# A change to a kernel

A Trainium2 kernel in Tile. Each change is traced through the code before it is run; then its result is given, and at the end why.

## The kernel

This version passes the check below. Lines that stand in the diff are not repeated here, as marked.

~~~python
from contextlib import ExitStack
import concourse.bass as bass
import concourse.tile as tile
from concourse import mybir
from concourse.masks import make_identity
from concourse._compat import with_exitstack
F32 = mybir.dt.float32
FR = mybir.dt.float32r
AF = mybir.ActivationFunctionType
ALU = mybir.AluOpType
ET = mybir.EngineType
AX = mybir.AxisListType
PSUM = bass.MemoryType.PSUM
X_A11, X_A12, X_A22, X_S1, X_S2, X_S3, X_S4 = range(7)
W_B11, W_B22, W_B21, W_T1, W_T2, W_T3, W_T4 = range(7)
PROD = {
    1: (X_A11, W_B11),
    2: (X_A12, W_B21),
    3: (X_S4, W_B22),
    4: (X_A22, W_T4),
    5: (X_S1, W_T1),
    6: (X_S2, W_T2),
    7: (X_S3, W_T3),
}
@with_exitstack
def kernel_body(
    ctx: ExitStack,
    tc: tile.TileContext,
    x: bass.AP,
    cx: bass.AP,
    Wq: bass.AP,
    bq: bass.AP,
    Wk: bass.AP,
    bk: bass.AP,
    Wv: bass.AP,
    bv: bass.AP,
    w_router: bass.AP,
    w_gating: bass.AP,
    w_gate: bass.AP,
    w_up: bass.AP,
    w_down: bass.AP,
    out: bass.AP,
):
    nc = tc.nc
    P = 128
    B, TQ, D = x.shape
    TK = cx.shape[1]
    E, _, FF = w_gate.shape
    KC = D // P
    NJ = FF // (2 * P)
    NT = B * TQ
    KT = 125
    NK = TK // KT
    G = 4
    GT = G * TQ
    NH = 2
    HT = NT // NH
    HB = B // NH
    N = HT // 2
    NTT = HT // P
    SCALE = 1.0 / 16.0
    EPS = 1e-5
    out_f = out.rearrange("b t d -> (b t) d")
    cpool = ctx.enter_context(tc.tile_pool(name="const", bufs=1))
    fpool = ctx.enter_context(tc.tile_pool(name="ffn", bufs=2))
    apool = ctx.enter_context(tc.tile_pool(name="attn", bufs=2))
    spool = ctx.enter_context(tc.tile_pool(name="small", bufs=3))
    pspool = ctx.enter_context(tc.tile_pool(name="ps", bufs=1, space=PSUM))
    def f(t):
        return t.bitcast(F32)
    def psum(tag, name):
        return pspool.tile([P, 512], F32, tag=tag, name=name)
    TAGS_ALL = ["a", "A", "B", "C", "D0", "D1", "D2", "D3"]
    tags = {"list": TAGS_ALL, "n": 0}
    def psa(shape, name):
        t = psum(tags["list"][tags["n"] % len(tags["list"])], name)
        tags["n"] += 1
        n = 1
        for s in shape[1:]:
            n *= s
        v = t[: shape[0], :n]
        if len(shape) == 3:
            v = v.rearrange("p (a b) -> p a b", a=shape[1])
        return v
    ident = cpool.tile([P, P], F32, name="ident")
    make_identity(nc, ident)
    nhalf = cpool.tile([P, G], F32, name="nhalf")
    nc.vector.memset(nhalf, -0.5)
    xs_hi = [cpool.tile([P, N], FR, name=f"xs_hi{i}") for i in range(7)]
    xs_lo = [cpool.tile([P, N], FR, name=f"xs_lo{i}") for i in range(7)]
    x1T = cpool.tile([P, KC, HT], F32, name="x1T")
    acc = [cpool.tile([P, D], F32, name=f"acc{t}") for t in range(NT // P)]
    cw = cpool.tile([P, NT // P, E], F32, name="cw")
    wv_sb = cpool.tile([P, KC, D], F32, name="wv_sb")
    m_sb = cpool.tile([P, KC, D], F32, name="m_sb")
    r_sb = cpool.tile([P, KC], F32, name="r_sb")
    bv_b = cpool.tile([P, D], F32, name="bv_b")
    v_b = cpool.tile([P, D], F32, name="v_b")
    bqk_b = cpool.tile([P, 1], F32, name="bqk_b")
    wr = cpool.tile([P, KC, 2 * E], F32, name="wr")
    xg = {}
    ctxs = {}
    def load_x(g):
# ... lines 104 to 129 stand in the diff
                for i in range(KC):
# ... lines 131 to 140 stand in the diff
                nc.tensor.matmul(
# ... lines 142 to 148 stand in the diff
                nc.tensor.matmul(
                    ps[:, i : i + 1], wT[:, 1, j, i * P : (i + 1) * P], bb[:, 0, j : j + 1],
# ... lines 151 to 158 stand in the diff
                ps[:, :D], bkb[:, j, :], wT[:, 0, j, :], start=(j == 0), stop=(j == KC - 1)
            )
        nc.vector.tensor_copy(v_b, ps[:, :D])
        ps = psa([P, 1], "ps_bqk")
        for j in range(KC):
            nc.tensor.matmul(
# ... lines 165 to 215 stand in the diff
                    ps, m_sb[:, k, m * P : (m + 1) * P], xnT[:, k, :],
# ... lines 217 to 269 stand in the diff
            for c in range(NK):
                nc.tensor.matmul(
                    ps[:, k, :], ct[:, c, k * P : (k + 1) * P], pT[:, c, :],
# ... lines 273 to 282 stand in the diff
        )
        t0 = b * TQ
        while t0 < (b + 1) * TQ:
            tt, p0 = divmod(t0, P)
# ... lines 287 to 344 stand in the diff
        nc.vector.reduce_sum(ps_, pr, axis=AX.X)
        nc.vector.tensor_scalar_add(ps_, ps_, 1e-9)
        nc.vector.reciprocal(ps_, ps_)
        nc.vector.tensor_mul(
            cw[:, h * NTT : (h + 1) * NTT, :], pr, ps_.unsqueeze(2).to_broadcast([P, NTT, E])
        )
    steps = [(h, e, j, m) for h in range(NH) for e in range(E) for j in range(NJ) for m in range(2)]
    wts = {}
    wds = {}
    raws = {}
    def load_raw(n):
        if n >= len(steps) or n in raws:
            return
        h, e, j, m = steps[n]
        src = (w_gate, w_up)[m]
        fs = slice(2 * j * P, (2 * j + 2) * P)
        raw = fpool.tile([P, 4, P], F32, tag="raw", name=f"raw{n}", bufs=4)
        nc.sync.dma_start(
            raw.rearrange("p (k s) f -> p k (s f)", k=KC),
            src[e, :, fs].rearrange("(k p) f -> p k f", p=P),
        )
        rd = None
        if m == 1:
            rd = fpool.tile([P, 2, D], F32, tag="rawd", name=f"rawd{n}", bufs=2)
            nc.sync.dma_start(rd, w_down[e, fs, :].rearrange("(s p) d -> p s d", p=P))
        raws[n] = (raw, rd)
    def load_t(n):
        if n >= len(steps):
            return
        load_raw(n)
        raw = raws[n][0]
        b12, b11, b22, b21 = (raw[:, i, :] for i in range(4))
        tt = fpool.tile([P, 4, P], F32, tag="tt", name=f"tt{n}", bufs=2)
        t1, t2, t3, t4 = (tt[:, i, :] for i in range(4))
        nc.gpsimd.tensor_sub(t1, b12, b11)
        nc.gpsimd.tensor_sub(t3, b22, b12)
        nc.gpsimd.tensor_sub(t2, b22, t1)
        nc.gpsimd.tensor_sub(t4, b21, t2)
        hi = fpool.tile([P, 7, P], FR, tag="whi", name=f"whi{n}", bufs=3)
        lo = fpool.tile([P, 7, P], FR, tag="wlo", name=f"wlo{n}", bufs=3)
        wts[n] = (hi, lo)
        tts[n] = tt
    def wparts(n):
        return ((slice(0, 3), raws[n][0][:, 1:4]), (slice(3, 7), tts[n]))
    def load_hi(n, part):
        if n < len(steps):
            d, w = wparts(n)[part]
            nc.scalar.copy(wts[n][0][:, d], w)
    def load_lo(n):
        if n < len(steps) and n not in ready:
            ready.add(n)
            for d, w in wparts(n):
                nc.gpsimd.tensor_sub(wts[n][1][:, d], w, f(wts[n][0][:, d]))
    ready = set()
    tts = {}
    def load_d(n):
        rd = raws[n][1]
        dhi = fpool.tile([P, 2, D], FR, tag="dhi", name=f"dhi{n}", bufs=2)
        dlo = fpool.tile([P, 2, D], FR, tag="dlo", name=f"dlo{n}", bufs=2)
        nc.scalar.copy(dhi, rd)
        nc.gpsimd.tensor_sub(dlo, rd, f(dhi))
        wds[n] = (dhi, dlo)
    PASSES = ((0, 0), (0, 1), (1, 0))
    downs = []
    banks = {}
    done = {}
    def down_group():
        n, h, e, fi, t, hs, first, last = downs.pop(0)
        if (h, e) not in banks:
            banks[(h, e)] = {}
        bk_ = banks[(h, e)]
        opening = t // 2 not in bk_
        if opening:
            bk_[t // 2] = psum(f"D{t // 2}", f"pd{h}_{e}_{t // 2}")
        pd = bk_[t // 2][:, (t % 2) * D : (t % 2 + 1) * D]
        for s, (a, w) in enumerate(PASSES):
            nc.tensor.matmul(
                pd, hs[a][:, t * P : (t + 1) * P], wds[n][w][:, fi, :],
                start=(opening and s == 0), stop=(last and s == 2), skip_group_check=True,
            )
        if last:
            done.setdefault(t // 2, []).append((h, e, t, pd))
    def gather(bank):
        if len(done.get(bank, ())) < min(2, NTT - 2 * bank):
            return
        for h, e, t, pd in done.pop(bank):
            tt = h * NTT + t
            nc.vector.scalar_tensor_tensor(
                acc[tt], pd, cw[:, tt, e : e + 1], acc[tt], op0=ALU.mult, op1=ALU.add
            )
            if e == E - 1:
                nc.sync.dma_start(out_f[tt * P : (tt + 1) * P, :], acc[tt])
    def prod(n, ps, i, start, stop):
        xi, wi = PROD[i]
        for s, (w, a) in enumerate(PASSES):
            nc.tensor.matmul(
                ps, wts[n][w][:, wi, :], (xs_hi, xs_lo)[a][xi],
# ... lines 442 to 457 stand in the diff
    def finish(*names):
# ... lines 459 to 465 stand in the diff
        load_t(n + 2)
        load_lo(n + 1)
        if up:
            hid = [
                (
                    fpool.tile([P, HT], FR, tag="hhi", name=f"hhi{n}_{F}", bufs=4),
                    fpool.tile([P, HT], FR, tag="hlo", name=f"hlo{n}_{F}", bufs=4),
# ... lines 473 to 553 stand in the diff
            order += [(0, t) for t in T_OF[1]] + [(0, 3)]
            order += [(1, t) for t in T_OF[0]] + [(1, 3)]
            seen = set()
            for F, t in order:
# ... lines 558 to 613 stand in the diff
            gather(bank)
_INS = [
    "x", "ctx_1024", "L0_xattn_Wq", "L0_xattn_bq", "L0_xattn_Wk", "L0_xattn_bk", "L0_xattn_Wv",
    "L0_xattn_bv", "L0_ffn_w_router", "L0_ffn_w_gating", "L0_ffn_w_gate", "L0_ffn_w_up",
    "L0_ffn_w_down",
]
_OUTS = [((16, 112, 256), "float32")]
def kernel(**inputs):
    import numpy as _np
    import concourse.bacc as _bacc
    import concourse.tile as _tile
    from concourse import mybir as _mybir
    from concourse.bass_utils import run_bass_kernel_spmd as _run
    nc = _bacc.Bacc("TRN2", target_bir_lowering=False, num_devices=1)
    arrays, args = {}, []
    for name in _INS:
        a = _np.ascontiguousarray(inputs[name])
        arrays[f"in_{name}_dram"] = a
        args.append(
            nc.dram_tensor(
                f"in_{name}_dram", a.shape, _mybir.dt.from_np(a.dtype), kind="ExternalInput"
            ).ap()
        )
    for i, (shape, dtype) in enumerate(_OUTS):
        dt = _mybir.dt.from_np(_np.dtype(dtype))
        args.append(nc.dram_tensor(f"out_{i}_dram", shape, dt, kind="ExternalOutput").ap())
    with _tile.TileContext(nc) as tc:
        kernel_body(tc, *args)
    r = _run(nc, [arrays], core_ids=[0])
    got = tuple(r.results[0][f"out_{i}_dram"] for i in range(len(_OUTS)))
    return got[0]
~~~

## The check

Each version is built for the chip and then run in the instruction-level simulator with its race detector on. The run must end, and the outputs must be finite and agree with the reference within bounds. A version can fail by a data race, a semaphore race, a deadlock, NaN or inf, wrong values, a read of memory that it has not written, or a refusal by the build. The simulator fills memory that was never written with NaN and refuses most reads of bytes that still belong to an earlier tile. Tile gives a tile its slot at its first write; tiles of one tag take their slots in the order in which the code first writes them, while other ready work may be reordered; a deadlock over slots is found when the kernel is built. The race detector takes semaphore waits and drains, with what follows from them, as order. Queue order serves between TensorE's matmuls and transposes, except in the row-tile case below; on another engine it does not order a compute instruction's write after an earlier compute instruction's read, whatever the distance. It also counts as data races, when nothing orders them, two engines on one PSUM bank and 32-partition quadrant, reads included; two matmuls from different row tiles of one tiling mode into one bank and quadrant; and two Pool instructions in which different Q7 cores both read or both write the same 16 partitions, the cores being counted from each operand's start partition. A wait on an engine's compute instruction covers its earlier compute instructions. Most reads of SBUF or PSUM bytes last written under another tensor's name are refused, padding included.

## Change 1, to the kernel above

~~~diff
--- before.py
+++ after.py
@@ -104,26 +104,25 @@
         t = apool.tile([TQ, G, D], F32, tag="xg", name=f"xg{g}")
         nc.sync.dma_start(t, x[g * G : (g + 1) * G].rearrange("b t d -> t b d"))
         xg[g] = t
-    def load_ctx(b):
-        t = apool.tile([KT, NK, D], F32, tag="ctx", name=f"ctx{b}", bufs=3)
+    def load_ctx(b, pool=apool, tag="ctx", bufs=2):
+        t = pool.tile([KT, NK, D], F32, tag=tag, name=f"ctx{b}", bufs=bufs)
         nc.sync.dma_start(t, cx[b].rearrange("(c p) d -> p c d", p=KT))
         ctxs[b] = t
-    def setup():
-        load_x(0)
-        wn = fpool.tile([P, 2, KC, D], F32, tag="hhi", name="wn", bufs=4)
-        wT = fpool.tile([P, 2, KC, D], F32, tag="hlo", name="wT", bufs=4)
+    wn = fpool.tile([P, 2, KC, D], F32, tag="hhi", name="wn", bufs=4)
+    wT = fpool.tile([P, 2, KC, D], F32, tag="hlo", name="wT", bufs=4)
+    bb = spool.tile([P, 2, KC], F32, tag="bb", name="bb", bufs=1)
+    bkb = cpool.tile([P, KC, P], F32, name="bkb")
+    def load_weights():
         nc.scalar.dma_start(wn[:, 0], Wq.rearrange("(c p) d -> p c d", p=P))
         nc.scalar.dma_start(wn[:, 1], Wk.rearrange("(c p) d -> p c d", p=P))
-        bb = spool.tile([P, 2, KC], F32, tag="bb", name="bb", bufs=1)
         with nc.allow_non_contiguous_dma(reason="bias columns"):
             nc.scalar.dma_start(bb[:, 0], bq.rearrange("(c p) -> p c", p=P))
             nc.scalar.dma_start(bb[:, 1], bk.rearrange("(c p) -> p c", p=P))
-        load_ctx(0)
-        load_ctx(1)
         nc.scalar.dma_start(bv_b, bv.rearrange("(o d) -> o d", o=1).to_broadcast([P, D]))
         nc.scalar.dma_start(wv_sb, Wv.rearrange("(c p) d -> p c d", p=P))
         nc.scalar.dma_start(wr[:, :, :E], w_router.rearrange("(c p) e -> p c e", p=P))
         nc.scalar.dma_start(wr[:, :, E:], w_gating.rearrange("(c p) e -> p c e", p=P))
+    def turn_weights():
         for s in range(2):
             for j in range(KC):
                 ps = psa([P, D], f"ps_w{s}{j}")
@@ -131,10 +130,8 @@
                     nc.tensor.transpose(
                         ps[:, i * P : (i + 1) * P], wn[:, s, i, j * P : (j + 1) * P], ident
                     )
-                if j == 0:
-                    nc.vector.tensor_copy(wT[:, s, j, :], ps)
-                else:
-                    nc.scalar.copy(wT[:, s, j, :], ps)
+                nc.scalar.copy(wT[:, s, j, :], ps)
+    def join_weights():
         for i in range(KC):
             ps = psa([P, D], f"ps_m{i}")
             for j in range(KC):
@@ -142,7 +139,9 @@
                     ps, wT[:, 0, j, i * P : (i + 1) * P], wT[:, 1, j, :],
                     start=(j == 0), stop=(j == KC - 1),
                 )
-            nc.vector.tensor_copy(m_sb[:, i, :], ps)
+            nc.scalar.copy(m_sb[:, i, :], ps)
+    def join_biases():
+        nc.vector.tensor_copy(bkb, bb[:, 1, :].unsqueeze(2).to_broadcast([P, KC, P]))
         ps = psa([P, KC], "ps_r")
         for i in range(KC):
             for j in range(KC):
@@ -151,8 +150,6 @@
                     start=(j == 0), stop=(j == KC - 1),
                 )
         nc.vector.tensor_copy(r_sb, ps)
-        bkb = apool.tile([P, KC, P], F32, tag="junk", name="bkb", bufs=1)
-        nc.vector.tensor_copy(bkb, bb[:, 1, :].unsqueeze(2).to_broadcast([P, KC, P]))
         ps = psa([P, D + 1], "ps_vb")
         for j in range(KC):
             nc.tensor.matmul(
@@ -165,51 +162,49 @@
                 ps, bkb[:, j, :], bb[:, 0, j : j + 1], start=(j == 0), stop=(j == KC - 1)
             )
         nc.vector.tensor_copy(bqk_b, ps)
-    def layernorm_stats(src, n, nm):
-        st = spool.tile([TQ, n, nc.vector.BN_STATS_DIM], F32, tag=f"st{n}", name=f"st{nm}")
-        mv = spool.tile([TQ, n, nc.vector.BN_AGGR_DIM], F32, tag=f"mv{n}", name=f"mv{nm}")
-        for i in range(n):
-            nc.vector.bn_stats(st[:, i, :], src(i))
-            nc.vector.bn_aggr(mv[:, i, :], st[:, i, :])
-        rs = spool.tile([TQ, n], F32, tag=f"rs{n}", name=f"rs{nm}")
-        nc.vector.tensor_scalar_add(rs, mv[:, :, 1], EPS)
-        nc.gpsimd.tensor_tensor(rs, rs, nhalf[:TQ, :n], op=ALU.pow)
-        return mv, rs
     qkT = {}
     cs = {}
     def attn_group(g):
-        if g + 1 < B // G:
-            load_x(g + 1)
         xt = xg[g]
-        mv, rs = layernorm_stats(lambda i: xt[:, i, :], G, f"a{g}")
+        st = spool.tile([TQ, G, nc.vector.BN_STATS_DIM], F32, tag="st4", name=f"sta{g}", bufs=2)
+        mv = spool.tile([TQ, G, nc.vector.BN_AGGR_DIM], F32, tag="mv4", name=f"mva{g}", bufs=2)
+        rs = spool.tile([TQ, G], F32, tag="rs4", name=f"rsa{g}", bufs=2)
+        for i in range(G):
+            if i % 2 == 0:
+                yield "rest", 1
+            nc.vector.bn_stats(st[:, i, :], xt[:, i, :])
+            nc.vector.bn_aggr(mv[:, i, :], st[:, i, :])
+        nc.vector.tensor_scalar_add(rs, mv[:, :, 1], EPS)
+        nc.gpsimd.tensor_tensor(rs, rs, nhalf[:TQ, :G], op=ALU.pow)
         xn = apool.tile([TQ, G, D], F32, tag="xn", name=f"xn{g}", bufs=1)
         for i in range(G):
+            if i % 2 == 0:
+                yield "rest", 1
             nc.vector.tensor_scalar(
                 xn[:, i, :], xt[:, i, :], mv[:, i, 0:1], rs[:, i : i + 1],
                 op0=ALU.subtract, op1=ALU.mult,
             )
+            nc.gpsimd.tensor_add(xt[:, i, :], xt[:, i, :], bv_b[:TQ])
         xnT = apool.tile([P, KC, GT], F32, tag="xnT", name=f"xnT{g}", bufs=1)
+        c = spool.tile([TQ, G], F32, tag="c", name=f"c{g}", bufs=2)
+        junk = apool.tile([TQ, D], F32, tag="junk", name=f"junk{g}", bufs=1)
         for k in range(KC):
-            yield
+            yield "end", 0
             ps = psa([P, GT], f"ps_xT{g}_{k}")
             for i in range(G):
                 nc.tensor.transpose(
                     ps[:, i * TQ : (i + 1) * TQ], xn[:, i, k * P : (k + 1) * P], ident[:TQ, :TQ]
                 )
             nc.scalar.copy(xnT[:, k, :], ps)
-        c = spool.tile([TQ, G], F32, tag="c", name=f"c{g}", bufs=2)
-        junk = apool.tile([TQ, D], F32, tag="junk", name=f"junk{g}", bufs=1)
-        for i in range(G):
-            nc.vector.tensor_tensor_reduce(
-                out=junk, in0=xn[:, i, :], in1=v_b[:TQ], scale=1.0, scalar=0.0,
-                op0=ALU.mult, op1=ALU.add, accum_out=c[:, i : i + 1],
-            )
-            nc.gpsimd.tensor_add(xt[:, i, :], xt[:, i, :], bv_b[:TQ])
+            for i in range(2 * k, 2 * k + 2):
+                nc.vector.tensor_tensor_reduce(
+                    out=junk, in0=xn[:, i, :], in1=v_b[:TQ], scale=1.0, scalar=0.0,
+                    op0=ALU.mult, op1=ALU.add, accum_out=c[:, i : i + 1],
+                )
         nc.vector.tensor_scalar(c, c, bqk_b[:TQ], None, op0=ALU.add)
-        cs[g] = c
         qk = apool.tile([P, KC, GT], F32, tag="qkT", name=f"qkT{g}")
         for m in range(KC):
-            yield
+            yield "end", 0
             ps = psa([P, GT], f"ps_qk{g}_{m}")
             for k in range(KC):
                 nc.tensor.matmul(
@@ -217,53 +212,53 @@
                     start=(k == 0), stop=(k == KC - 1),
                 )
             nc.scalar.activation(qk[:, m, :], ps, AF.Identity, bias=r_sb[:, m : m + 1])
+        cs[g] = c
         qkT[g] = qk
-    def attn_batch(b):
+    def attn_batch(b, spread):
         g, i = divmod(b, G)
-        for bb in (b + 1, b + 2):
-            if bb < B and bb not in ctxs:
-                load_ctx(bb)
         ct = ctxs[b]
         ctT = apool.tile([P, KC, TK], F32, tag="ctT", name=f"ctT{b}")
         for k in range(KC):
-            yield
+            yield "mid", k
             ps = psa([P, TK], f"ps_cT{b}_{k}")
             for c in range(NK):
                 nc.tensor.transpose(
                     ps[:, c * KT : (c + 1) * KT], ct[:, c, k * P : (k + 1) * P], ident[:KT, :KT]
                 )
-            if k == 0:
+            if k == 0 or spread:
                 nc.scalar.copy(ctT[:, k, :], ps)
             else:
                 nc.vector.tensor_copy(ctT[:, k, :], ps)
-        yield
-        while g not in qkT:
-            yield
+        yield "end", 1
         sc = psa([TQ, TK], f"ps_s{b}")
         for k in range(KC):
             nc.tensor.matmul(
                 sc, qkT[g][:, k, i * TQ : (i + 1) * TQ], ctT[:, k, :],
                 start=(k == 0), stop=(k == KC - 1),
             )
+        if spread:
+            yield "head", 0
         mx = spool.tile([TQ, 1], F32, tag="mx", name=f"mx{b}")
         nc.vector.reduce_max(mx, sc, axis=AX.X)
         cb = cs[g][:, i : i + 1]
         nc.vector.tensor_scalar(mx, mx, cb, None, op0=ALU.add)
         nb = spool.tile([TQ, 1], F32, tag="nb", name=f"nb{b}")
         nc.vector.tensor_scalar(nb, cb, mx, SCALE, op0=ALU.subtract, op1=ALU.mult)
-        yield
+        yield "act", 0
         p = apool.tile([TQ, TK], F32, tag="p", name=f"p{b}")
         l = spool.tile([TQ, 1], F32, tag="l", name=f"l{b}")
         nc.scalar.activation(p, sc, AF.Exp, bias=nb, scale=SCALE, accum_out=l)
-        yield
+        yield "end", 0
         pT = apool.tile([KT, NK, TQ], F32, tag="pT", name=f"pT{b}")
         ps = psa([KT, NK, TQ], f"ps_pT{b}")
         for c in range(NK):
             nc.tensor.transpose(ps[:, c, :], p[:, c * KT : (c + 1) * KT], ident[:TQ, :TQ])
-        nc.vector.tensor_copy(pT, ps)
+        if spread:
+            yield "act", 1
+        nc.scalar.copy(pT, ps)
         rl = spool.tile([TQ, 1], F32, tag="rl", name=f"rl{b}")
         nc.vector.reciprocal(rl, l)
-        yield
+        yield "mid", 1
         aT = apool.tile([P, KC, TQ], F32, tag="aT", name=f"aT{b}", bufs=1)
         ps = psa([P, KC, TQ], f"ps_aT{b}")
         for k in range(KC):
@@ -273,10 +268,12 @@
                     start=(c == 0), stop=(c == NK - 1),
                 )
         nc.scalar.copy(aT, ps)
-        yield
+        yield "mid", 0
         po = psa([TQ, D], f"ps_o{b}")
         for k in range(KC):
             nc.tensor.matmul(po, aT[:, k, :], wv_sb[:, k, :], start=(k == 0), stop=(k == KC - 1))
+        if spread:
+            yield "tail", 0
         x1 = apool.tile([TQ, D], F32, tag="x1", name=f"x1_{b}", bufs=2)
         nc.vector.scalar_tensor_tensor(
             x1, po, rl, xg[g][:, i, :], op0=ALU.mult, op1=ALU.add
@@ -287,58 +284,54 @@
             n = min(P - p0, (b + 1) * TQ - t0)
             nc.sync.dma_start(acc[tt][p0 : p0 + n, :], x1[t0 - b * TQ : t0 - b * TQ + n, :])
             t0 += n
-        mv, rs = layernorm_stats(lambda _: x1, 1, f"b{b}")
+        st = spool.tile([TQ, nc.vector.BN_STATS_DIM], F32, tag="st1", name=f"stb{b}")
+        mv = spool.tile([TQ, nc.vector.BN_AGGR_DIM], F32, tag="mv1", name=f"mvb{b}")
+        nc.vector.bn_stats(st, x1)
+        nc.vector.bn_aggr(mv, st)
+        rs = spool.tile([TQ, 1], F32, tag="rs1", name=f"rsb{b}")
+        nc.vector.tensor_scalar_add(rs, mv[:, 1:2], EPS)
+        nc.gpsimd.tensor_tensor(rs, rs, nhalf[:TQ, :1], op=ALU.pow)
+        yield "rest", 1
         x1n = apool.tile([TQ, D], F32, tag="x1n", name=f"x1n{b}", bufs=1)
-        nc.vector.tensor_scalar(
-            x1n, x1, mv[:, 0, 0:1], rs, op0=ALU.subtract, op1=ALU.mult
-        )
-        yield
+        nc.vector.tensor_scalar(x1n, x1, mv[:, 0:1], rs, op0=ALU.subtract, op1=ALU.mult)
+        yield "mid", 1
         ps = psa([P, KC, TQ], f"ps_x1T{b}")
         for k in range(KC):
             nc.tensor.transpose(ps[:, k, :], x1n[:, k * P : (k + 1) * P], ident[:TQ, :TQ])
         cols = slice((b % HB) * TQ, (b % HB + 1) * TQ)
         nc.scalar.copy(x1T[:, :, cols], ps)
-    def pieces(c0, c1):
-        n = c1 - c0
-        a11, a12 = (x1T[:, k, c0:c1] for k in range(KC))
-        a21, a22 = (x1T[:, k, N + c0 : N + c1] for k in range(KC))
-        s = [
-            fpool.tile([P, N], F32, tag="s", name=f"sx{c0}_{i}", bufs=10)[:, :n] for i in range(4)
-        ]
-        nc.vector.tensor_add(s[0], a21, a22)
-        nc.gpsimd.tensor_sub(s[2], a11, a21)
-        nc.vector.tensor_sub(s[1], s[0], a11)
-        nc.vector.tensor_sub(s[3], a12, s[1])
-        src = (a11, a12, a22, s[0], s[1], s[2], s[3])
-        for i in (0, 4, 3, 1, 5, 2, 6):
-            nc.scalar.copy(xs_hi[i][:, c0:c1], src[i])
-            eng = nc.vector if i in (0, 3, 1, 6) else nc.gpsimd
-            eng.tensor_sub(xs_lo[i][:, c0:c1], src[i], f(xs_hi[i][:, c0:c1]))
-    def route(h):
-        lgT = apool.tile([2 * E, HT], F32, tag="xnT", name=f"lgT{h}", bufs=1)
-        for s in range(2):
-            ps = psa([2 * E, N], f"ps_lg{h}_{s}")
-            for k in range(KC):
-                nc.tensor.matmul(
-                    ps, wr[:, k, :], x1T[:, k, s * N : (s + 1) * N],
-                    start=(k == 0), stop=(k == KC - 1),
-                )
-            nc.scalar.copy(lgT[:, s * N : (s + 1) * N], ps)
-        yield
-        ps = psa([P, NTT, 2 * E], f"ps_lgt{h}")
-        for j in range(NTT):
-            nc.tensor.transpose(ps[:, j, :], lgT[:, j * P : (j + 1) * P], ident[: 2 * E, : 2 * E])
+    def blocks_of_x(c0, c1):
+        return [x1T[:, k, s * N + c0 : s * N + c1] for s in range(2) for k in range(KC)]
+    def split_x(i, src, c0, c1, eng):
+        nc.scalar.copy(xs_hi[i][:, c0:c1], src)
+        eng.tensor_sub(xs_lo[i][:, c0:c1], src, f(xs_hi[i][:, c0:c1]))
+    def logits(h, ps, j):
+        for k in range(KC):
+            nc.tensor.matmul(
+                ps[:, j, :], x1T[:, k, j * P : (j + 1) * P], wr[:, k, :],
+                start=(k == 0), stop=(k == KC - 1),
+            )
+    def route(h, ps=None):
+        if ps is None:
+            yield "mid", None
+            ps = psa([P, NTT, 2 * E], f"ps_lg{h}")
+            for j in range(NTT):
+                logits(h, ps, j)
+        yield "rest", 1
         lg = spool.tile([P, NTT, 2, E], F32, tag="lg", name=f"lg{h}", bufs=1)
         nc.vector.tensor_copy(lg, ps.rearrange("p j (s e) -> p j s e", s=2))
         mx = spool.tile([P, NTT, 2], F32, tag="lmx", name=f"lmx{h}", bufs=1)
         nc.vector.reduce_max(mx, lg, axis=AX.X)
         nc.vector.tensor_sub(lg, lg, mx.unsqueeze(3).to_broadcast([P, NTT, 2, E]))
+        yield "act", 0
         nc.scalar.activation(lg[:, :, 0, :], lg[:, :, 0, :], AF.Exp)
         nc.scalar.activation(lg[:, :, 1, :], lg[:, :, 1, :], AF.Exp, scale=10.0)
+        yield "rest", 1
         sm = spool.tile([P, NTT, 2], F32, tag="lsm", name=f"lsm{h}", bufs=1)
         nc.vector.reduce_sum(sm, lg, axis=AX.X)
         nc.vector.reciprocal(sm, sm)
         nc.vector.tensor_mul(lg, lg, sm.unsqueeze(3).to_broadcast([P, NTT, 2, E]))
+        yield "rest", 1
         pr = spool.tile([P, NTT, E], F32, tag="lpr", name=f"lpr{h}", bufs=1)
         nc.vector.tensor_mul(pr, lg[:, :, 0, :], lg[:, :, 1, :])
         ps_ = spool.tile([P, NTT], F32, tag="lps", name=f"lps{h}", bufs=1)
@@ -442,16 +435,20 @@
                 start=(start and s == 0), stop=(stop and s == 2), skip_group_check=True,
             )
     KEEP = 6
-    AHEAD = 2
+    def unwritten(d):
+        n, _, _, fi, t = d[:5]
+        halves = ((0,), (0, 1), (1,))[(t > 2) + (t > 3)]
+        return n == newest[0] and any(f"hlo{T}{1 - fi}" in carry for T in halves)
+    newest = [None]
     def fill(k):
         for _ in range(k):
-            if len(downs) > KEEP:
+            if len(downs) > KEEP and not unwritten(downs[0]):
                 down_group()
     sg = {}
     def tmp(tag, n, bufs=1):
         return fpool.tile([P, N], F32, tag=tag, name=f"{tag}_{n}", bufs=bufs)
     def silu(n, blk, src):
-        s = tmp("s", f"{n}s", 10) if blk == (0, 0) else src
+        s = tmp("s", f"{n}s", 11) if blk == (0, 0) else src
         nc.scalar.activation(s, src, AF.Silu)
         sg[blk] = s
     carry = {}
@@ -459,7 +456,31 @@
         for name in names:
             if name in carry:
                 carry.pop(name)()
-    def step(n):
+    def parts(hid, blk):
+        T, F = blk
+        return [t[:, T * N : (T + 1) * N] for t in hid[F]]
+    def keep_hidden(hid, blk):
+        hi, lo = parts(hid, blk)
+        s = sg[blk]
+        nc.scalar.copy(hi, s)
+        carry["hlo%d%d" % blk] = lambda: nc.vector.tensor_sub(lo, s, f(hi))
+    def put_off(hid, blk, src):
+        s = sg[blk]
+        hi, lo = parts(hid, blk)
+        carry["hf%d%d" % blk] = lambda: nc.vector.tensor_mul(s, s, src)
+        carry["hhi%d%d" % blk] = lambda: nc.scalar.copy(hi, s)
+        carry["hlo%d%d" % blk] = lambda: nc.vector.tensor_sub(lo, s, f(hi))
+    waiting = []
+    def offer(place, kind):
+        for it in waiting:
+            if it[1][0] == place and it[1][1] in (kind, None):
+                it[1] = next(it[0], None)
+                if it[1] is None:
+                    waiting.remove(it)
+                return
+    def background(gen):
+        waiting.append([gen, next(gen)])
+    def step(n, new_x=None):
         h, e, j, m = steps[n]
         up = m == 1
         load_raw(n + 3)
@@ -473,81 +494,77 @@
                 )
                 for F in range(2)
             ]
-        def part(i, blk):
-            T, F = blk
-            return hid[F][i][:, T * N : (T + 1) * N]
-        def hf(blk, src):
-            nc.vector.tensor_mul(sg[blk], sg[blk], src)
-        def hhi(blk):
-            nc.scalar.copy(part(0, blk), sg[blk])
-        def hlo(blk, s=None):
-            nc.vector.tensor_sub(part(1, blk), sg[blk] if s is None else s, f(part(0, blk)))
+        def product(ps, i, start, stop):
+            prod(n, ps, i, start, stop)
+            if new_x:
+                new_x(i)
         pa, pb, pc = (psum(t, f"p{t}{n}")[:, :N] for t in "ABC")
         finish("hf10", "hf01")
         if up:
+            finish("hlo11")
             gather(1)
-        prod(n, pa, 1, True, False)
+        offer("head", m)
+        product(pa, 1, True, False)
         v1 = tmp("v1", n, 2)
         nc.scalar.copy(v1, pa)
         finish("silu01", "hhi10", "hhi01")
-        prod(n, pb, 6, True, False)
-        w16 = tmp("s", f"{n}w", 10)
+        offer("act", m)
+        product(pb, 6, True, False)
+        w16 = tmp("s", f"{n}w", 11)
         nc.vector.tensor_add(w16, v1, pb)
-        finish("hlo11", "hlo10")
         if up:
+            finish("hlo10")
+            offer("rest", m)
             gather(2)
+        else:
+            finish("hlo00", "hlo01")
         load_hi(n + 2, 0)
-        prod(n, pc, 5, True, False)
+        product(pc, 5, True, False)
         fill(1)
-        prod(n, pa, 2, False, True)
+        product(pa, 2, False, True)
         if up:
-            hf((0, 0), pa)
+            nc.vector.tensor_mul(sg[(0, 0)], sg[(0, 0)], pa)
             load_hi(n + 2, 1)
             load_d(n)
         else:
             silu(n, (0, 0), pa)
             gather(3)
             load_hi(n + 2, 1)
-        prod(n, pb, 7, False, False)
-        u3 = tmp("s", f"{n}u", 10)
+        product(pb, 7, False, False)
+        u3 = tmp("s", f"{n}u", 11)
         nc.vector.tensor_add(u3, v1, pb)
         c22 = u3
         nc.vector.tensor_add(c22, u3, pc)
+        fill(2)
+        offer("mid", m)
+        fill(1)
         if up:
-            hhi((0, 0))
-            hlo((0, 0))
-        fill(2)
-        background()
-        fill(1)
-        if not up:
+            keep_hidden(hid, (0, 0))
+        else:
             gather(0)
             silu(n, (1, 1), c22)
-        prod(n, pb, 4, False, True)
-        c21 = tmp("s", f"{n}c", 10)
+        product(pb, 4, False, True)
+        c21 = tmp("s", f"{n}c", 11)
         nc.vector.tensor_add(c21, v1, pb)
         if up:
-            hf((1, 1), c22)
-            hhi((1, 1))
+            nc.vector.tensor_mul(sg[(1, 1)], sg[(1, 1)], c22)
+            keep_hidden(hid, (1, 1))
         else:
             silu(n, (1, 0), c21)
-            finish("hlo01")
+            offer("tail", m)
         fill(2)
-        prod(n, pc, 3, False, True)
+        product(pc, 3, False, True)
         c12 = w16
         nc.vector.tensor_add(c12, w16, pc)
         fill(1)
+        offer("end", m)
         if up:
-            b11, b10, b01 = sg[(1, 1)], sg[(1, 0)], sg[(0, 1)]
-            def mul_hi(blk, s, src):
-                carry["hf%d%d" % blk] = lambda: nc.vector.tensor_mul(s, s, src)
-                carry["hhi%d%d" % blk] = lambda: nc.scalar.copy(part(0, blk), s)
-                carry["hlo%d%d" % blk] = lambda: hlo(blk, s)
-            mul_hi((1, 0), b10, c21)
-            mul_hi((0, 1), b01, c12)
-            carry["hlo11"] = lambda: hlo((1, 1), b11)
+            for blk, src in (((1, 0), c21), ((0, 1), c12)):
+                put_off(hid, blk, src)
         else:
             carry["silu01"] = lambda: silu(n, (0, 1), c12)
-        if m == 1:
+        if up:
+            newest[0] = n
             T_OF = (range(0, 3), range(4, NTT), range(3, 4))
             order = [(0, t) for t in T_OF[0]]
             order += [(1, t) for t in T_OF[1]]
@@ -558,56 +575,130 @@
                 last = j == NJ - 1 and t in seen
                 seen.add(t)
                 downs.append((n, h, e, 1 - F, t, hid[F], j == 0, last))
-    setup()
-    def attn_first(upto, window):
-        todo = []
-        for b in range(upto):
-            if b % G == 2 and b + 2 < upto:
-                todo.append(attn_group(b // G + 1))
-            todo.append(attn_batch(b))
-        live = [attn_group(0)]
-        while todo or live:
-            while todo and len(live) < window:
-                live.append(todo.pop(0))
-            for it in list(live):
-                if next(it, "end") == "end":
-                    live.remove(it)
-    attn_first(HB, 4)
-    for n in range(2):
-        load_t(n)
-        load_hi(n, 0)
-        load_hi(n, 1)
-    load_lo(0)
-    for c in range(2):
-        pieces(c * N // 2, (c + 1) * N // 2)
-    for _ in route(0):
-        pass
+    ctx.enter_context(tc.manual_schedule(engines={ET.PE, ET.DVE, ET.Activation, ET.Pool}))
+    V, GP = nc.vector, nc.gpsimd
+    def go(gen, n=1):
+        for _ in range(n):
+            next(gen, None)
+    def ctx_early(b):
+        load_ctx(b, fpool, ("hhi", "hlo")[b % 2], 4)
+    FIRST = HB
+    load_x(0)
+    load_weights()
+    for b in range(4):
+        ctx_early(b)
+    load_x(1)
+    groups = {0: attn_group(0)}
+    batches = {}
+    at = {b: 0 for b in range(B)}
+    def batch(b, n=1):
+        if b not in batches:
+            batches[b] = attn_batch(b, False)
+            next(batches[b])
+        go(batches[b], n)
+        at[b] += n
+    go(groups[0], 3)
+    turn_weights()
+    batch(0, 2)
+    go(groups[0], 2)
+    batch(1, 2)
+    join_weights()
+    join_biases()
+    go(groups[0], 4)
+    lg0 = {}
+    a_sum = [tmp("s", f"sx{i}", 11) for i in range(4)]
+    def sums(c0, c1):
+        a11, a12, a21, a22 = blocks_of_x(c0, c1)
+        s1, s2, s3, s4 = (t[:, c0:c1] for t in a_sum)
+        nc.vector.tensor_add(s1, a21, a22)
+        nc.vector.tensor_sub(s2, s1, a11)
+        split_x(X_S2, s2, c0, c1, V)
+        split_x(X_S1, s1, c0, c1, GP)
+        nc.vector.tensor_sub(s3, a11, a21)
+        split_x(X_S3, s3, c0, c1, V)
+        split_x(X_A22, a22, c0, c1, GP)
+        nc.vector.tensor_sub(s4, a12, s2)
+        split_x(X_S4, s4, c0, c1, V)
+    def tick(t):
+        if t % 2 == 0 and t // 2 + 3 <= FIRST - 1:
+            ctx_early(t // 2 + 3)
+        for s in ((4, 2, 6, 0, 8) if t % 2 == 0 else (5, 3, 1, 7)):
+            b = (t - s) // 2
+            if 0 <= b < HB and at[b] == s:
+                batch(b)
+            if b == HB - 1 and s in (0, 2):
+                pass
+    half = N // 2
+    for t in range(2, 2 * HB + 7):
+        tick(t)
+        if t == 2:
+            groups[1] = attn_group(1)
+        if 2 <= t <= 10:
+            go(groups[1], 2 if t == 2 else 1)
+        if t == 12:
+            load_x(2)
+            groups[2] = attn_group(2)
+        if t in (8, 9):
+            load_t(t - 8)
+            load_hi(t - 8, 0)
+            load_hi(t - 8, 1)
+        if t == 11:
+            load_lo(0)
+        if 13 <= t <= 22:
+            go(groups[2], 2 if t == 14 else 1)
+        if t == 15:
+            split_x(X_A11, blocks_of_x(0, N)[0], 0, N, GP)
+        if t == 16:
+            split_x(X_A12, blocks_of_x(0, N)[1], 0, N, GP)
+            lg0["ps"] = None
+        if t == 19:
+            sums(0, half)
+    sums(half, N)
+    ps_lg = psa([P, NTT, 2 * E], "ps_lg0")
+    for j in range(NTT):
+        logits(0, ps_lg, j)
     tags["list"] = ["a"]
     def second_half():
         for b in range(HB, B):
-            if b % G == 0:
-                yield from attn_group(b // G)
-                yield
-            yield from attn_batch(b)
-            yield
-    bg = second_half()
+            if b + 1 < B:
+                load_ctx(b + 1)
+            yield from attn_batch(b, True)
+    def sums_later():
+        a11, a12, a21, a22 = blocks_of_x(0, N)
+        for i in range(2):
+            t = apool.tile([P, KC, GT], F32, tag="qkT", name=f"sx{i}b")
+            a_sum[2 * i], a_sum[2 * i + 1] = t[:, 0, :], t[:, 1, :]
+        s1, s2, s3, s4 = a_sum
+        for o, u, v, op in (
+            (s1, a21, a22, ALU.add), (s2, s1, a11, ALU.subtract),
+            (s3, a11, a21, ALU.subtract), (s4, a12, s2, ALU.subtract),
+        ):
+            yield "rest", None
+            nc.gpsimd.tensor_tensor(o, u, v, op=op)
+    def new_x(i):
+        a11, a12, a21, a22 = blocks_of_x(0, N)
+        k = PROD[i][0]
+        src = (a11, a12, a22, *a_sum)[k]
+        split_x(k, src, 0, N, V if k in (X_A11, X_S1, X_S3) else GP)
+    def all_second():
+        yield from second_half()
+        yield from route(1)
+        yield from sums_later()
+    load_x(3)
+    load_ctx(HB)
     per_half = len(steps) // NH
-    ctx.enter_context(tc.manual_schedule(engines={ET.PE, ET.DVE, ET.Activation, ET.Pool}))
-    def background():
-        next(bg, None)
     for n in range(len(steps)):
+        if n == 0:
+            background(route(0, ps_lg))
+            background(attn_group(3))
+        if n == 2:
+            background(all_second())
+            waiting.sort(key=lambda it: it[0].gi_code is attn_group.__code__)
         if n == per_half:
-            for _ in bg:
-                pass
-            for c in range(2):
-                pieces(c * N // 2, (c + 1) * N // 2)
-            for _ in route(1):
-                pass
-        step(n)
-        if n % 2 == 1:
-            background()
+            assert not waiting
+        step(n, new_x if n == per_half - 1 else None)
     KEEP = 0
-    finish("hf10", "hf01", "hhi10", "hhi01", "hlo11", "hlo10", "hlo01")
+    finish("hf10", "hf01", "hlo11", "hhi10", "hhi01", "hlo00", "hlo10", "hlo01")
     while downs:
         down_group()
         for bank in range(4):
~~~

### Trace

1. The diff in order.
 - `load_ctx`: pool/tag arguments, `bufs` 3 to 2. `wn`, `wT`, `bb` move out, `bkb` becomes a const tile. `setup` splits into `load_weights`, `turn_weights`, `join_weights`, `join_biases`, with more evacuations on ScalarE.
 - `layernorm_stats` is inlined. `attn_group`, `attn_batch`, `route` now yield (place, kind). `pieces` becomes `blocks_of_x`/`split_x`. `logits` writes token-major into PSUM.
 - `unwritten`/`newest` guard `fill`; tag `s` goes 10 to 11. `keep_hidden`/`put_off` defer the `hlo` writes. `offer`/`waiting` replace `background`.
 - The driver: manual schedule from the start, `tick`, `sums`, `second_half`, `sums_later`, `new_x`.

2. Shapes: B=16, TQ=112, D=256, so KC=2, NT=1792, HT=896, HB=8, N=448, NTT=7, GT=448. E, FF and TK are not printed; a score row in one bank needs TK ≤ 512, so NK ≤ 4 and a ctx tile is at most 4096 bytes, the size of `wn`, in tags hhi/hlo. Space: `s` grows 1792 bytes and `bkb` 1024, while ctx loses a slot (4096 if NK=4); the growth is small.

3. Group 0: does its generator finish with its inputs ready? It has 8 yields, 9 segments. `go(groups[0], 3)`, then 2, then 4 makes 9. `v_b`, `m_sb`, `r_sb`, `bqk_b` are first needed in segment 6 onward, after `join_biases()`. `bv_b` is loaded by `load_weights()`. Closed.

4. Batch pipeline: with `spread` false a batch has 9 segments s=0..8, and `tick` runs s at t=2b+s. Batches 0 and 1 have s=0,1 done early. `ctT` (2 slots) is written at s=0,1 and read at s=2; an even tick runs s=2 of b before s=0 of b+1. `aT`, `x1n` (1 slot) are consumed one tick later, before the next write two ticks later. `qkT[1]` is set on the 9th segment at t=9; batch 4 reads it at t=10. Group 2 finishes at t=20.

5. Slots in hhi/hlo: ctx4 to ctx7 load at t=2,4,6,8. hhi takes `wn`, ctx0, ctx2, ctx4; ctx6 takes a slot already released by `turn_weights`. hlo takes ctx1, ctx3, `wT`, ctx5; ctx7 takes one whose last read (`join_biases`) was emitted earlier. `load_x(2)` at t=12 follows `tick(12)`, where batch 3 does s=6, the last read of xg0. `load_x(3)` follows batch 7's s=6 at t=20. Every wait points back.

6. First-half x1T reads: A11 at t=15 needs columns 0..447, batches 0..3; batch 3's s=8 is t=14. `sums(0, half)` at t=19 needs columns to 671, batches 0..5; batch 5's s=8 is t=18. `sums(half, N)` follows t=22, batch 7's s=8. All are written first.

7. `ps_lg0` is copied only at `offer("rest", m)`, which runs only when `up`, so in step 1. Does step 0 need its bank? psa count: 4 + 2 + 2 + 2 + 3 + 4 = 17 before the loop; in it 8·7−4 = 52 plus 8 for groups 1 and 2; the index is 77, and 77 mod 8 = 5, tag "D1". Step 0 uses A, B and C. D1 is first opened by a down group in step 2, after the copy. No cycle. Between `sc` and its exp at most 6 other psa calls fall, so the rotation does not wrap onto it.

8. Offers in the second half, from n=2. One spread batch: mid0 (n), mid1 and end1 (n+1), head0, act0, end0 (n+2), act1, mid1 (n+3), mid0, tail0 (n+4), rest1, mid1 (n+5): 6 steps. Eight batches run over steps 2..49. `route(1)`: mid 50, rest 51, act 52, rest 53, rest 55. `sums_later`: rest 57, 59, 61, 63. With per_half = 64 this ends inside step 63, where s4 is emitted before product 3, whose `new_x(3)` reads it; s3 (61) precedes product 7. E·NJ is not printed; 64 agrees exactly with the assert.

9. Does group 3 arrive in time? `route(0)` takes rest at 1, 3, 5 and act at 2; batch 8 takes rest at 7. Group 3 gets rest at 9, 11, 15, 17, then end0 at 18, 20, 24, 26 (batches hold 4, 10, 16, 22). Batch 12 starts at 26 and reads `qkT[3]` at end1 in step 27. Bank "a": `sc` is held from end1 to act0 of the next step, pT's from end0 to the next step's act1, `po` from mid to tail; no other psa falls in these gaps. Closed.

10. Deferred `hlo`: hlo00 and hlo01 are finished in the even step before any `fill`; hlo11 and hlo10 in the next up step before any `fill`. In step 2 the 14 downs run t=0,1,2 with F=0 (hlo00 written), then F=1, t=4 needs hlo11, which `unwritten` finds in `carry`, so it stops. Step 3 does 5, leaving 6, the steady state. Columns of t=3 (384..511) cross 448 and `halves` gives (0,1). Later, an even step runs 6 old downs and one new, F=0 t=0.

11. Gather order at an expert boundary: up step runs idx 1..7 of 14; the even step runs idx 8, `gather(3)`, idx 9..11, `gather(0)` (t=0,1 are done), idx 12, 13, then the new expert opens D0. The next up step emits `gather(1)`, `gather(2)` before opening D1, D2. `cw` for h=0 is written in step 5, before the first gather if NJ=4. hid and `wds` of pair p−2 are fully read in even step p, before pair p's writes.

12. `s` with 11 slots: an even step holds four old sg tiles, two of them freed at hlo00/hlo01, plus the new ones; fewer than 11 are live, and `a_sum` is released before step 0. `sums_later` takes qkT slots after batch 15.

13. `new_x`: each X index occurs in one `PROD` entry, so overwriting `xs_hi[k]` after `prod(n, ps, i)` comes after its last first-half reader, and the tile tracking adds the wait. Pool operands all start at partition 0 and lie in SBUF; the Trainium skill bars GpSimd from PSUM. In `logits` each k group closes before the next starts in the bank; the Trainium skill says `first_mm` clears bits, not data, so earlier columns stay.

14. Forecast: nothing followed to a failure. The riskiest new access is the down pass on `hs[1]`, closed by `not unwritten(downs[0])`; next is `ps_lg0`, closed by landing on D1. The residue is the tight offer timetable and unprinted E, NJ. A pass is expected.

Verdict before the run: it passes the check (chance of passing: 80 in 100).

### Result

The version deadlocked.

~~~text
DeadlockException: Deadlock detected!
Tile ctx12_2657 (needed by I-2658, InstDMACopy from kernel.py::109) is waiting for a slot of tag 'ctx' of pool 'attn' (bufs=2); all of that tag's slots are held by ctx10_1531, ctx11_2088.
Tile pd0_1_0_1954 (needed by I-1955, InstMatmult from kernel.py::414) is waiting for a slot of tag 'D0' of pool 'ps' (bufs=1); all of that tag's slots are held by pd0_0_0_1057.
Tile rawd17_2117 (needed by I-2118, InstDMACopy from kernel.py::362) is waiting for a slot of tag 'rawd' of pool 'ffn' (bufs=2); all of that tag's slots are held by rawd13_1725, rawd15_1920.
Tile raw18_2200 (needed by I-2201, InstDMACopy from kernel.py::355) is waiting for a slot of tag 'raw' of pool 'ffn' (bufs=4); all of that tag's slots are held by raw14_1816, raw15_1918, raw16_2019, raw17_2115.
If the tiles on a line above must be live at the same time, raise bufs= for their tag or give some of them another tag.
  line 731, in kernel: with _tile.TileContext(nc) as tc:
~~~

## Trying a fix

The message has `pd0_1_0`, expert 1's first down tile, waiting for D0, held by `pd0_0_0`; the ctx, raw and rawd waits follow. `unwritten` tests names without a step number. In an up step `keep_hidden` puts the new pair's hlo00 and hlo11 into `carry` while `newest[0]` still names the previous pair, so its finished downs are refused. Recounted, steps 2 to 11 run 3, 5, 7, 4, 7, 4, 7, 5, 7, 7 downs: 56, exactly expert 0's if NJ is 4, as is likely. Step 12's first `fill` then opens D0 on in-order TensorE before that step's `gather(0)`. The change's guard set this off. `newest` has to advance before `keep_hidden`; moving a gather would leave the false refusals.

~~~diff
--- before.py
+++ after.py
@@ -502,4 +502,5 @@
         finish("hf10", "hf01")
         if up:
+            newest[0] = n
             finish("hlo11")
             gather(1)
@@ -565,5 +566,4 @@
             carry["silu01"] = lambda: silu(n, (0, 1), c12)
         if up:
-            newest[0] = n
             T_OF = (range(0, 3), range(4, NTT), range(3, 4))
             order = [(0, t) for t in T_OF[0]]
~~~

An up step now refuses no older down; all four hlo writes of that pair precede its first `fill`. The even step still guards hlo11 and hlo10. Steps then run 3, 5, 7, 7 downs, so step 10 emits `gather(0)` before its seventh down opens D0, and step 11 gathers banks 1 and 2 before their reopening. No space is added. The remaining risk is a later fault past step 12 that the deadlock hid, such as the offer timetable. Chance of passing: 83 in 100.

The patched version passed the check.

The pass confirms that the false refusals started the deadlock: with `newest[0]` advanced first, the build orders every instruction and the outputs agree. NJ = 4 stays an inference from unprinted shapes. The patch, which was not run on a chip, cures the fault, adds no wait and gives up nothing of the change. An opening in `down_group` still relies on the pace of `fill` for its bank's gather.

## Why change 1 failed

The rule, from the code and the message: each D tag has one slot and the manually scheduled engines keep code order, so the gathers that release a bank have to be emitted before the matmul that reopens it when, as in step 12, products whose results DVE reads ahead of the gather stand behind that matmul. Before the change `fill` had no guard: above `KEEP` each turn ran a down, and that steady pace alone kept this order.

On a chip. The build stops while the instructions are being ordered, so no program exists and nothing reaches a chip.

The trace in hindsight. Step 10 went wrong: "Step 3 does 5, leaving 6, the steady state." It took for granted that the guard refuses nothing after step 2, and checked only the real `hlo` writes. Running step 5 with `carry` as it stands at each `fill` would have shown index 5 refused and three turns lost.

Step 11 built on this: "up step runs idx 1..7 of 14". In the failing version, from step 10 on, every even step starts at index 0. So an expert boundary at the pair pushed in step 7, or at a later one, opens D0 before `gather(0)`, whatever NJ is; the unprinted shape was not needed. Step 14 named the right expression but weighed it only for unwritten data, not for skipped work. In the patched version the counts of steps 10 and 11 come true.

The D1 count in step 7 (index 77) holds on recount.

To carry over. When a guard makes a paced queue skip a turn, run the counts through several steps, with the guard's names as they stand at each call, and check that every one-slot bank's release is still emitted before its next opening.
